# A change to a kernel

A Trainium2 kernel in Tile. Each change is traced through the code before it is run; then its result is given, and at the end why.

## The inputs

The reference program's inputs, by name, type and shape:

~~~text
x: float32 [4, 64, 64, 96]
L0_conv_in_proj_w: float32 [384, 96]
L0_conv_conv_w: float32 [192, 1, 3, 3]
L0_conv_conv_b: float32 [192]
L0_conv_x_proj_weight: float32 [4, 38, 192]
L0_conv_dt_projs_weight: float32 [4, 192, 6]
L0_conv_dt_projs_bias: float32 [4, 192]
L0_conv_A_logs: float32 [768, 16]
L0_conv_Ds: float32 [768]
L0_conv_out_norm_w: float32 [192]
L0_conv_out_norm_b: float32 [192]
L0_conv_out_proj_w: float32 [96, 192]
L1_conv_in_proj_w: float32 [384, 96]
L1_conv_conv_w: float32 [192, 1, 3, 3]
L1_conv_conv_b: float32 [192]
L1_conv_x_proj_weight: float32 [4, 38, 192]
L1_conv_dt_projs_weight: float32 [4, 192, 6]
L1_conv_dt_projs_bias: float32 [4, 192]
L1_conv_A_logs: float32 [768, 16]
L1_conv_Ds: float32 [768]
L1_conv_out_norm_g: float32 [192]
L1_conv_out_norm_b: float32 [192]
L1_conv_out_proj_w: float32 [96, 192]
L2_attn_Wqkv: float32 [96, 288]
L2_attn_bqkv: float32 [288]
L2_attn_Wff: float32 [96, 96]
L2_attn_bff: float32 [96]
L2_ffn_W1: float32 [384, 96]
L2_ffn_b1: float32 [384]
L2_ffn_W2: float32 [96, 384]
L2_ffn_b2: float32 [96]
L3_attn_Wqkv: float32 [96, 288]
L3_attn_bqkv: float32 [288]
L3_attn_Wff: float32 [96, 96]
L3_attn_bff: float32 [96]
L3_ffn_W1: float32 [384, 96]
L3_ffn_b1: float32 [384]
L3_ffn_W2: float32 [96, 384]
L3_ffn_b2: float32 [96]
~~~

## The kernel

This version passes the check below. Parts that the changes do not touch are left out, as marked.

~~~python
from contextlib import ExitStack
import concourse.bass as bass
import concourse.tile as tile
from concourse import mybir
from concourse._compat import with_exitstack
from concourse.masks import make_identity
F32 = mybir.dt.float32
BF16 = mybir.dt.bfloat16
F16 = mybir.dt.float16
E5M2 = mybir.dt.float8e5
AF = mybir.ActivationFunctionType
ALU = mybir.AluOpType
PSUM = bass.MemoryType.PSUM
DRAM = bass.MemoryType.DRAM
NB = 4
HW = 64
L = HW * HW
C = 96
DI = 192
D0 = 128
D1 = DI - D0
NS = 16
R = 6
K = 4
NP = 32 * 3
ND = 2 * 2 * NS
NC = ND + 2 * R
BR = slice(2 * NS, ND)
T = 1024
NG = 2
LAG = 3
OWN, SHARED = "VAVAVAVGVAVAVAVG", "VVVGVAVGVVVGVAVG"
NT = L // 128
HID = 4 * C
EPS = 1e-5
P_CONV, P_CB, P_A, P_DTB, P_D = 0, 9, 10, 10 + K * NS, 14 + K * NS
P_ALL = 18 + K * NS
class InOrder:
    def __init__(self, tc):
        for name in ("tensor", "vector", "scalar", "gpsimd"):
            setattr(self, name, InOrderEngine(tc, getattr(tc.nc, name)))
        self.sync = tc.nc.sync
class InOrderEngine:
    def __init__(self, tc, engine):
        self.tc, self.engine = tc, engine
    def __getattr__(self, op):
        def traced(*args, **kwargs):
            return self.tc.keep_in_program_order(getattr(self.engine, op)(*args, **kwargs))
        return traced
def rstd_of(nc, pool, var, shape, tag, half):
    ve = pool.tile(shape, F32, name=f"{tag}_ve")
    nc.vector.tensor_scalar(ve, var, EPS, None, ALU.add)
    rs = pool.tile(shape, F32, name=f"{tag}_rs")
    nc.gpsimd.tensor_tensor(rs, ve, half, ALU.pow)
    return rs
def scan_layer(tc, cst, ident, half, x_src, x_dst, zg, w):
    nc = tc.nc
    with ExitStack() as layer:
        pw = layer.enter_context(tc.tile_pool(name="s_w", bufs=1))
        pu = layer.enter_context(tc.tile_pool(name="s_u", bufs=1))
        py = layer.enter_context(tc.tile_pool(name="s_y", bufs=2, space=DRAM))
        par = pw.tile([128, 2, P_ALL], F32, name="par")
        nc.sync.dma_start(out=par, in_=w["par"].rearrange("s p c -> p s c"))
        wi = pw.tile([C, 2 * DI], F32, name="wi")
        nc.sync.dma_start(out=wi, in_=w["wi"])
        amat = pw.tile([128, 2, K * NS], F32, name="amat")
        nc.scalar.activation(amat, par[:, :, P_A : P_A + K * NS], AF.Exp)
        nc.vector.tensor_scalar(amat, amat, -1.0, None, ALU.mult)
        dsum = pw.tile([128, 2, 1], F32, name="dsum")
        nc.vector.tensor_reduce(dsum, par[:, :, P_D : P_D + K], mybir.AxisListType.X, ALU.add)
        for pr in range(NB // 2):
            u = [pu.tile([128, L], F32, name=f"u{j}", tag=f"u{j}") for j in range(3)]
            y = py.tile([2, L, DI], F32, name="y")
            scan_inputs(tc, cst, ident, half, x_src, zg, par, wi, pr, u)
            scan_pair(tc, cst, ident, par, amat, dsum, w, u, y)
            scan_outputs(tc, ident, half, x_src, x_dst, zg, w, pr, y)
def scan_inputs(tc, cst, ident, half, x_src, zg, par, wi, pr, u):
    nc = tc.nc
    with ExitStack() as stage:
        pa = stage.enter_context(tc.tile_pool(name="a", bufs=1))
        p2 = stage.enter_context(tc.tile_pool(name="a2", bufs=3))
        pp = stage.enter_context(tc.tile_pool(name="a_ps", bufs=2, space=PSUM))
        diag = pa.tile([128, 2, 9, 128], F32, name="diag")
        for s in range(2):
            for tap in range(9):
                eng = nc.vector if tap % 2 else nc.gpsimd
                eng.tensor_scalar(diag[:, s, tap], ident, par[:, s, P_CONV + tap : P_CONV + tap + 1], None, ALU.mult)
        def padded(name):
            img = pa.tile([128, HW + 2, HW + 2], F32, name=name, tag=name)
            nc.gpsimd.memset(img[:, 0], 0.0)
            nc.gpsimd.memset(img[:, HW + 1], 0.0)
            nc.gpsimd.memset(img[:, 1 : HW + 1, 0:1], 0.0)
            nc.gpsimd.memset(img[:, 1 : HW + 1, HW + 1 : HW + 2], 0.0)
            return img
        def conv(img, s, out):
            for c in range(8):
                ps = pp.tile([128, 8, HW], F32, name="cps", tag="mm", bufs=4)
                for tap in range(9):
                    dy, dx = divmod(tap, 3)
                    nc.tensor.matmul(
                        ps,
                        diag[:, s, tap],
                        img[:, 8 * c + dy : 8 * c + dy + 8, dx : dx + HW],
                        start=(tap == 0),
                        stop=(tap == 8),
                    )
                nc.scalar.activation(
                    out[:, 512 * c : 512 * c + 512],
                    ps.rearrange("p h w -> p (h w)"),
                    AF.Silu,
                    bias=par[:, s, P_CB : P_CB + 1],
                )
        both = padded("img_both")
        for i in range(2):
            b = 2 * pr + i
            xn = pa.tile([C, L], F32, name="xn", tag="xn")
            stats = p2.tile([C, 8, 6], F32, name="stats")
            for g in range(8):
                xt = p2.tile([128, 4, C], F32, name="xt")
                at = b * L + g * 512
                nc.sync.dma_start(out=xt, in_=x_src[at : at + 512, :].rearrange("(j p) c -> p j c", p=128))
                ps = pp.tile([C, 512], F32, name="tps", tag="tp")
                for j in range(4):
                    nc.tensor.transpose(ps[:, 128 * j : 128 * j + 128], xt[:, j], ident)
                nc.scalar.copy(xn[:, 512 * g : 512 * g + 512], ps)
                nc.vector.bn_stats(stats[:, g], ps)
            mv = p2.tile([C, 2], F32, name="mv")
            nc.vector.bn_aggr(mv, stats.rearrange("c g s -> c (g s)"))
            gm = pp.tile([C, 1], F32, name="gm", tag="tp")
            nc.tensor.matmul(gm, cst["group"], mv[:, 0:1], start=True, stop=True)
            mean = p2.tile([C, 1], F32, name="mean")
            nc.vector.tensor_copy(mean, gm)
            dev = p2.tile([C, 1], F32, name="dev")
            nc.vector.tensor_tensor(dev, mv[:, 0:1], mean, ALU.subtract)
            spread = p2.tile([C, 1], F32, name="spread")
            nc.vector.scalar_tensor_tensor(spread, dev, dev, mv[:, 1:2], ALU.mult, ALU.add)
            gv = pp.tile([C, 1], F32, name="gv", tag="tp")
            nc.tensor.matmul(gv, cst["group"], spread, start=True, stop=True)
            rs = rstd_of(nc, p2, gv, [C, 1], "gn", half[:C, 0:1])
            for g in range(4):
                cols = slice(1024 * g, 1024 * g + 1024)
                nc.vector.tensor_scalar(xn[:, cols], xn[:, cols], mean, rs, ALU.subtract, ALU.mult)
            own = padded("img_own")
            for c in range(8):
                rows = slice(1 + 8 * c, 9 + 8 * c)
                ps = pp.tile([128, 8, HW], F32, name="ips", tag="mm", bufs=4)
                nc.tensor.matmul(ps, wi[:, :D0], xn[:, 512 * c : 512 * c + 512], start=True, stop=True)
                nc.vector.tensor_copy(own[:, rows, 1 : HW + 1], ps)
                half_rows = slice(D1 * i, D1 * i + D1)
                ps = pp.tile([128, 8, HW], F32, name="ips", tag="mm", bufs=4)
                nc.tensor.matmul(ps[half_rows], wi[:, D0:DI], xn[:, 512 * c : 512 * c + 512], start=True, stop=True)
                nc.vector.tensor_copy(both[half_rows, rows, 1 : HW + 1], ps[half_rows])
            for g in range(8):
                zs = p2.tile([128, 4, DI], F32, name="zs")
                for h in range(2):
                    ps = pp.tile([128, 2, DI], F32, name="zps", tag="z")
                    for j in range(2):
                        at = 512 * g + 256 * h + 128 * j
                        nc.tensor.matmul(ps[:, j], xn[:, at : at + 128], wi[:, DI:], start=True, stop=True)
                    nc.scalar.activation(zs[:, 2 * h : 2 * h + 2], ps, AF.Silu)
                nc.scalar.dma_start(out=zg[b, g], in_=zs)
            conv(own, 0, u[i])
        conv(both, 1, u[2])
def scan_pair(tc, cst, ident, par, amat, dsum, w, u, y):
    nc = InOrder(tc)
    with ExitStack() as stage:
        pk = stage.enter_context(tc.tile_pool(name="b_k", bufs=2))
        p1 = stage.enter_context(tc.tile_pool(name="b_1", bufs=1))
        p2 = stage.enter_context(tc.tile_pool(name="b_2", bufs=2))
        pm = stage.enter_context(tc.tile_pool(name="b_ps", bufs=1, space=PSUM))
        pd = stage.enter_context(tc.tile_pool(name="b_d", bufs=2, space=DRAM))
        sel = p1.tile([NP, NS, 256], BF16, name="sel")
        nc.sync.dma_start(out=sel, in_=cst["sel"])
        def part(t, tr, c):
            v = t.rearrange("p (h w) -> p w h", w=HW) if tr else t.rearrange("p (h w) -> p h w", w=HW)
            return v[:, 16 * c : 16 * c + 16]
        weights = {}
        def load_weights(k):
            wx = pk.tile([128, 3, NC], F32, name="wx")
            nc.sync.dma_start(out=wx, in_=w["wx"][k])
            wdt = pk.tile([NC, 3, 128], F32, name="wdt")
            nc.sync.dma_start(out=wdt, in_=w["wdt"][k])
            weights[k] = wx, wdt
        def project(k, uv):
            wx = weights[k][0]
            bparts = p2.tile([NP, T], BF16, name="bparts")
            cdt = p2.tile([NC, T], F32, name="cdt")
            crow = pd.tile([ND, T], F32, name="crow")
            bt = p2.tile([128, T // 128, 2 * NS], F32, name="bt")
            projected.append((uv, bparts, crow, cdt, bt))
            for hf, places in enumerate((((0, 6), (0, 8)), ((0, 14), (1, 0)))):
                yield places[0]
                ps = pm.tile([NC, 512], F32, name="xps", tag="m")
# ... lines 194 to 199 left out
            ps = pm.tile([128, T // 128, 2 * NS], F32, name="btps", tag="m")
# ... lines 201 to 204 left out
            rest = p2.tile([ND, T], F32, name="rest", bufs=1)
            mid = p2.tile([ND, T], BF16, name="mid", bufs=1)
# ... lines 207 to 215 left out
        def discretise(k, j, uv, cdt):
            wdt = weights[k][1]
            bias = par[:, j // 2, P_DTB + k : P_DTB + k + 1]
            delta = p2.tile([128, T], F32, name="delta")
            du = p2.tile([128, T], F32, name="du")
            dut = p2.tile([128, T // 128, 128], F32, name="dut")
            made.append((delta, du, dut))
            yield 2
            ps = pm.tile([128, T], F32, name="dps", tag="m")
# ... lines 225 to 234 left out
            ps = pm.tile([128, T // 128, 128], F32, name="dups", tag="m")
# ... lines 236 to 239 left out
            yield None
        def spread(to, crow, j, row):
            for i in range(2) if j == 2 else (j,):
                half = to[D1 * i : D1 * i + D1] if j == 2 else to
                at = row + NS * i
                nc.sync.dma_start(out=half, in_=crow[at : at + to.shape[1]].partition_broadcast(D1 if j == 2 else 128))
        steps = [(k, ci, j) for k in range(K) for ci in range(L // T) for j in range(3)]
        projected, made = [], []
        def chunk_of(k, ci):
            return k % 2 == 1, L // T - 1 - ci if k >= 2 else ci
        def begin_project(k, ci):
            tr, c = chunk_of(k, ci)
            return project(k, [part(t, tr, c) for t in u])
        def begin_discretise(at):
            k, _, j = steps[at]
            uv, _, _, cdt, _ = projected[at // 3]
            return discretise(k, j, uv, cdt)
        def drive(pieces, place):
            while pieces and pieces[0] == place:
                pieces[0] = next(pieces[1])
        groups = [(at, n) for at in range(len(steps)) for n in range(0, NS, NG)]
        of = (0, 128, 64)
        def maker(g, i):
            at, n0 = groups[g]
            return (SHARED if steps[at][2] == 2 else OWN)[n0 + i]
        def exp_of(out, g, i):
            at, n0 = groups[g]
            k, _, j = steps[at]
            col = k * NS + n0 + i
            nc.scalar.activation(out, made[at][0], AF.Exp, scale=amat[:, j // 2, col : col + 1])
        def start_ahead(g):
            at, n0 = groups[g]
            das, xs = {}, {}
            for i in range(NG):
                if maker(g, i) == "A":
                    xs[i] = outer(g, i)
                if maker(g, i) != "G":
                    das[i] = p2.tile([128, T], F32, name="da", bufs=4)
                    exp_of(das[i], g, i)
            return das, xs
        def outer(g, i):
            at, n0 = groups[g]
            j = steps[at][2]
            dut, bt = made[at][2], projected[at // 3][4]
            x = p2.tile([128, T // 128, 128], F32, name="x")
            for t in range(T // 128):
                for im, cols in ((0, slice(0, D1)), (1, slice(D1, 128))) if j == 2 else ((j, slice(0, 128)),):
                    col = NS * im + n0 + i
                    nc.scalar.mul(x[:, t, cols], dut[:, t, cols], bt[:, t, col : col + 1])
            return x
        def start_cb(g):
            at, n0 = groups[g]
            cb = p2.tile([128, NG, T], F32, name="cb")
            spread(cb, projected[at // 3][2], steps[at][2], n0)
            return cb
        bbs = {}
        def start_bb(g):
            at, n0 = groups[g]
            for i in range(NG):
                if maker(g, i) == "G":
                    bbs[g, i] = p2.tile([128, 1, T], F32, name="bb", bufs=1)
                    spread(bbs[g, i], projected[at // 3][2], steps[at][2], 2 * NS + n0 + i)
        def start_dbu(g):
            out = {}
            for i in range(NG):
                if (g, i) in bbs:
                    out[i] = p2.tile([128, T], F32, name="dbu", bufs=1)
                    nc.gpsimd.tensor_tensor(out[i], made[groups[g][0]][1], bbs.pop((g, i))[:, 0], ALU.mult)
            return out
        def start_bp(g, i, xs):
            at, n0 = groups[g]
            _, _, j = steps[at]
            bp = pm.tile([128, T], F32, name="bp", bufs=2)
# ... lines 313 to 328 left out
        sums, kept = {}, {}
        def add_up(g, i, h):
            at, n0 = groups[g]
            n = n0 + i
            if n == 0:
                sums[at] = yp = pm.tile([128, T // 128, 128], F32, name="yp")
                if at in skips:
                    onto_time(yp, skips.pop(at), True, False)
                else:
                    before = kept.pop(at)
                    for t in range(0, T // 128, 4):
                        nc.tensor.matmul(yp[:, t : t + 4], ident, before[:, t : t + 4], start=True, stop=False)
            onto_time(sums[at], h[:, i], False, n == NS - 1)
        def onto_time(yp, v, first, final):
            for t in range(T // 128):
                nc.tensor.matmul(
                    yp[:, t],
                    v[:, 128 * t : 128 * t + 128],
                    ident,
                    start=first and t % 4 == 0,
                    stop=final and t % 4 == 3,
                    is_transpose=True,
                )
        skips = {}
        def start_skip(at):
            k, _, j = steps[at]
            if k == 0:
                skips[at] = p2.tile([128, T], F32, name="skip", bufs=1)
                nc.scalar.mul(
                    skips[at].rearrange("p (a b) -> p a b", b=HW), projected[at // 3][0][j], dsum[:, j // 2]
                )
        def places(at, tile_):
            k, ci, j = steps[at]
            tr, c = chunk_of(k, ci)
            for i in range(2) if j == 2 else (j,):
                to, cols = (slice(D0, DI), slice(D1 * i, D1 * i + D1)) if j == 2 else (slice(0, D0), slice(0, D0))
                if tr:
                    v = y[i].rearrange("(h w) d -> h w d", w=HW)
                    for a in range(2):
                        yield tile_[HW * a : HW * a + HW, :, cols], v[:, 16 * c + a : 16 * c + 16 : 2, to]
                else:
                    v = y[i, T * c : T * c + T, to]
                    yield tile_[:, :, cols], v.rearrange("(t p) d -> p t d", p=128)
        def load_kept(at):
            if steps[at][0]:
                kept[at] = p2.tile([128, T // 128, 128], F32, name="kept", bufs=1)
                for tile_, there in places(at, kept[at]):
                    nc.sync.dma_start(out=tile_, in_=there)
        def finish_sum(at):
            tile_ = p2.tile([128, T // 128, 128], F32, name="ysum", bufs=1)
            nc.scalar.copy(tile_, sums.pop(at))
            for tile_, there in places(at, tile_):
                nc.sync.dma_start(out=there, in_=tile_)
        load_weights(0)
        for _ in begin_project(0, 0):
            pass
        for _ in begin_discretise(0):
# ... lines 386 to 390 left out
        def sum_of(g):
            for i in range(NG):
                add_up(g, i, hs[g])
            del hs[g]
        def begun(pieces):
            return [next(pieces), pieces]
        for g, (at, n0) in enumerate(groups):
            k, ci, j = steps[at]
            rev, first, final = k >= 2, ci == 0, ci == L // T - 1
            if n0 == 0:
                if first and j == 0:
                    last = [pk.tile([128, NS], F32, name=f"last{i}", tag=f"last{i}") for i in range(3)]
# ... lines 403 to 419 left out
            hs[g] = h = p2.tile([128, NG, T], F32, name="h", bufs=LAG + 1)
            du = made[at][1]
            for i in range(NG):
                if maker(g, i) == "V":
                    nc.vector.tensor_tensor(bps[i], du, bps[i], ALU.mult)
            way = slice(None, None, -1) if rev else slice(None)
            for i in range(NG):
                nc.vector.tensor_tensor_scan(
                    h[:, i, way],
                    (da[i] if i in da else bps[i])[:, way],
                    (bps[i] if i in da else dbu[i])[:, way],
                    0.0 if first else last[j][:, n0 + i : n0 + i + 1],
                    ALU.mult,
                    ALU.add,
                )
            drive(discretising, n0)
            if n0 == NG * (LAG - 1) and at > 0:
                finish_sum(at - 1)
            drive(projecting, (j, n0))
            if not final:
                nc.gpsimd.tensor_copy(last[j][:, n0 : n0 + NG], h[:, :, 0] if rev else h[:, :, T - 1])
            for i in range(NG):
                nc.gpsimd.tensor_tensor(h[:, i], h[:, i], cb[:, i], ALU.mult)
        for g in range(len(groups) - LAG, len(groups)):
            sum_of(g)
        finish_sum(len(steps) - 1)
def scan_outputs(tc, ident, half, x_src, x_dst, zg, w, pr, y):
    nc = tc.nc
    with ExitStack() as stage:
        pc = stage.enter_context(tc.tile_pool(name="c", bufs=1))
        p2 = stage.enter_context(tc.tile_pool(name="c2", bufs=3))
        pp = stage.enter_context(tc.tile_pool(name="c_ps", bufs=2, space=PSUM))
        wo = pc.tile([C, 2, C], F32, name="wo")
        nc.sync.dma_start(out=wo, in_=w["wo"])
        norm = pc.tile([128, 2, DI], F32, name="norm")
        nc.sync.dma_start(out=norm, in_=w["norm"].partition_broadcast(128))
        for g in range(NT // 2):
            zs = p2.tile([128, 2, 2, DI], F32, name="zs")
            xr = p2.tile([128, 2, 2, C], F32, name="xr")
            for i in range(2):
                b = 2 * pr + i
                nc.sync.dma_start(out=zs[:, :, i], in_=zg[b, g // 2, :, 2 * (g % 2) : 2 * (g % 2) + 2])
                at = b * L + 256 * g
                nc.sync.dma_start(out=xr[:, :, i], in_=x_src[at : at + 256, :].rearrange("(t p) c -> p t c", p=128))
            ys = p2.tile([128, 2, 2, DI], F32, name="ys")
            for i in range(2):
                at = 256 * g
                nc.sync.dma_start(out=ys[:, :, i], in_=y[i, at : at + 256].rearrange("(t p) d -> p t d", p=128))
            stats = p2.tile([128, 2, 2, 6], F32, name="ystats")
            mv = p2.tile([128, 2, 2, 2], F32, name="ymv")
            for t in range(2):
                for i in range(2):
                    nc.vector.bn_stats(stats[:, t, i], ys[:, t, i])
                    nc.vector.bn_aggr(mv[:, t, i], stats[:, t, i])
            rs = rstd_of(nc, p2, mv[:, :, :, 1], [128, 2, 2], "ln", half[:, 0:4].rearrange("p (t i) -> p t i", i=2))
            yn = p2.tile([128, 2, 2, DI], F32, name="yn")
            for t in range(2):
                for i in range(2):
                    nc.vector.tensor_scalar(
                        yn[:, t, i], ys[:, t, i], mv[:, t, i, 0:1], rs[:, t, i : i + 1], ALU.subtract, ALU.mult
                    )
            ynf = yn.rearrange("p t i d -> p (t i) d")
            for e, eng in ((0, nc.vector), (1, nc.gpsimd)):
                row = norm[:, e : e + 1].to_broadcast([128, 4, DI])
                eng.tensor_tensor(ynf, ynf, row, ALU.add if e else ALU.mult)
            nc.gpsimd.tensor_tensor(yn, yn, zs, ALU.mult)
            po = pp.tile([128, 2, 2, C], F32, name="po")
            for t in range(2):
                pt = pp.tile([C, 2, 2, 128], F32, name="pt")
                for i in range(2):
                    for q in range(2):
                        nc.tensor.transpose(pt[:, i, q], yn[:, t, i, C * q : C * q + C], ident)
                gt = p2.tile([C, 2, 2, 128], F32, name="gt")
                nc.scalar.copy(gt, pt)
                for i in range(2):
                    for q in range(2):
                        nc.tensor.matmul(po[:, t, i], gt[:, i, q], wo[:, q], start=(q == 0), stop=(q == 1))
            xo = p2.tile([128, 2, 2, C], F32, name="xo")
            nc.vector.tensor_tensor(xo, xr, po, ALU.add)
            for i in range(2):
                at = (2 * pr + i) * L + 256 * g
                nc.gpsimd.dma_start(out=x_dst[at : at + 256, :].rearrange("(t p) c -> p t c", p=128), in_=xo[:, :, i])
def token_norm(nc, pool, pp, ident, half, t, out):
    stats = pool.tile([128, NT, 6], F32, name="tstats")
    mv = pool.tile([128, NT, 2], F32, name="tmv")
    for j in range(NT):
        nc.vector.bn_stats(stats[:, j], t[:, j])
        nc.vector.bn_aggr(mv[:, j], stats[:, j])
    rs = rstd_of(nc, pool, mv[:, :, 1], [128, NT], "tn", half)
    tn = pool.tile([128, NT, C], F32, name="tn")
    for j in range(NT):
        eng = nc.gpsimd if j % 4 == 3 else nc.vector
        eng.tensor_scalar(tn[:, j], t[:, j], mv[:, j, 0:1], rs[:, j : j + 1], ALU.subtract, ALU.mult)
    for g in range(NT // 4):
        ps = pp.tile([C, 512], F32, name="tnps", tag="tp")
        for j in range(4):
            nc.tensor.transpose(ps[:, 128 * j : 128 * j + 128], tn[:, 4 * g + j], ident)
        nc.scalar.activation(out[:C, 512 * g : 512 * g + 512], ps, AF.Copy, saturate=False)
def attention(tc, cst, ident, half, tok, w):
    nc = tc.nc
    with ExitStack() as stage:
        p1 = stage.enter_context(tc.tile_pool(name="t1", bufs=1))
        p2 = stage.enter_context(tc.tile_pool(name="t2", bufs=2))
        pp = stage.enter_context(tc.tile_pool(name="t_ps", bufs=2, space=PSUM))
        wqkv = p1.tile([C + 1, 3 * C], F32, name="wqkv")
        nc.sync.dma_start(out=wqkv[:C], in_=w["Wqkv"])
        nc.sync.dma_start(out=wqkv[C : C + 1], in_=w["bqkv"].unsqueeze(0))
        wff = p1.tile([C, C], F32, name="wff")
        nc.sync.dma_start(out=wff, in_=w["Wff"])
        for b in range(NB):
            t = tok[b]
            tnt = p2.tile([C + 1, L], F32, name="tnt")
            nc.gpsimd.memset(tnt[C : C + 1], 1.0)
            token_norm(nc, p2, pp, ident, half, t, tnt)
            qt = p2.tile([C + 1, L], F32, name="qt")
            nc.gpsimd.memset(qt[C : C + 1], 1.0)
            for c in range(L // 512):
                cols = slice(512 * c, 512 * c + 512)
                ps = pp.tile([C, 512], F32, name="qps", tag="mm")
                nc.tensor.matmul(ps, wqkv[:, :C], tnt[:, cols], start=True, stop=True)
                nc.scalar.copy(qt[:C, cols], ps)
            vk = pp.tile([C, C], F32, name="vk", tag="vk", bufs=1)
            for g in range(NT // 2):
                ps = pp.tile([128, 2, 2 * C], F32, name="kvps", tag="mm")
# ... lines 544 to 546 left out
                kv = p2.tile([128, 2, 2 * C], F32, name="kv", bufs=3)
# ... lines 548 to 556 left out
            heads = p2.tile([C, C], F32, name="heads")
            nc.vector.tensor_tensor(heads, cst["heads"], vk, ALU.mult)
            ps = pp.tile([C, C], F32, name="wps", tag="vk", bufs=1)
            nc.tensor.matmul(ps, heads, wff, start=True, stop=True)
            wq = p2.tile([C + 1, C], F32, name="wq")
            nc.sync.dma_start(out=wq[C : C + 1], in_=w["bff"].unsqueeze(0))
            nc.vector.tensor_copy(wq[:C], ps)
            for g in range(NT // 4):
                po = pp.tile([128, 4, C], F32, name="ops", tag="o")
# ... lines 566 to 570 left out
def ffn(tc, ident, half, tok, w, out=None):
    nc = tc.nc
    NH = HID // 128
    with ExitStack() as stage:
        p1 = stage.enter_context(tc.tile_pool(name="f1", bufs=1))
        p2 = stage.enter_context(tc.tile_pool(name="f2", bufs=2))
        pp = stage.enter_context(tc.tile_pool(name="f_ps", bufs=2, space=PSUM))
        def quantised(shape, src, name, back=False):
            raw = p1.tile(shape, F32, name=name)
            nc.sync.dma_start(out=raw, in_=src)
            q = p1.tile(shape, E5M2, name=name + "q")
            nc.vector.tensor_copy(q, raw, saturate=False)
            if back:
                nc.vector.tensor_copy(raw, q)
                return raw
            return q
# ... lines 587 to 590 left out
        for b in range(NB):
            t = tok[b]
            xq = p2.tile([C, L], E5M2, name="xq")
            token_norm(nc, p2, pp, ident, half, t, xq)
            for c in range(L // 512):
                cols = slice(512 * c, 512 * c + 512)
                hq = p2.tile([128, NH, 512], E5M2, name="hq")
                for k in range(NH):
                    ps = pp.tile([128, 512], F32, name="hps", tag="mm", bufs=3)
                    nc.tensor.matmul(ps, w1[:, 128 * k : 128 * k + 128], xq[:, cols], start=True, stop=True)
                    h = p2.tile([128, 512], F16, name="h16")
                    nc.scalar.copy(h, ps)
                    hb = p2.tile([128, 512], F16, name="hb16")
                    nc.vector.tensor_scalar(hb, h, b1[:, k : k + 1], 0.0, ALU.add, ALU.max)
                    nc.gpsimd.tensor_copy(hq[:, k], hb, saturate=False)
                po = pp.tile([128, 4, C], F32, name="ops", tag="o")
                for j in range(4):
                    for k in range(NH):
                        nc.tensor.matmul(
                            po[:, j], hq[:, k, 128 * j : 128 * j + 128], w2[:, k], start=(k == 0), stop=(k == NH - 1)
                        )
                o = p2.tile([128, 4, C], F16, name="o16")
                nc.scalar.copy(o, po)
                ob = p2.tile([128, 4, C], F16, name="ob16")
                nc.vector.tensor_tensor(ob, o, b2.to_broadcast([128, 4, C]), ALU.add)
                tg = t[:, 4 * c : 4 * c + 4]
                nc.vector.tensor_tensor(tg, tg, ob, ALU.add)
            if out is not None:
                nc.sync.dma_start(out=out[b * L : (b + 1) * L, :].rearrange("(p j) c -> p j c", j=NT), in_=t)
@with_exitstack
def hybrid_kernel(ctx: ExitStack, tc: tile.TileContext, a):
    nc = tc.nc
    cpool = ctx.enter_context(tc.tile_pool(name="const", bufs=1))
    dram = ctx.enter_context(tc.tile_pool(name="dram", bufs=1, space=DRAM))
    ident = cpool.tile([128, 128], F32, name="ident")
    make_identity(nc, ident)
    half = cpool.tile([128, NT], F32, name="half")
    nc.vector.memset(half, -0.5)
    cst = {"sel": a["c_sel"]}
    for name in ("group", "heads"):
        cst[name] = cpool.tile([C, C], F32, name=name)
        nc.sync.dma_start(out=cst[name], in_=a[f"c_{name}"])
    x = a["x"]
    for n in range(2):
        x_next = dram.tile([NB * L, C], F32, name=f"x{n + 1}")
        zg = dram.tile([NB, 8, 128, 4, DI], F32, name=f"zg{n}")
        w = {k: a[f"l{n}_{k}"] for k in ("par", "wi", "wx", "wdt", "norm", "wo")}
        scan_layer(tc, cst, ident, half, x, x_next, zg, w)
        x = x_next
    ptok = ctx.enter_context(tc.tile_pool(name="tok", bufs=1))
    tok = []
    for b in range(NB):
        tok.append(ptok.tile([128, NT, C], F32, name=f"tok{b}"))
        nc.sync.dma_start(out=tok[b], in_=x[b * L : (b + 1) * L, :].rearrange("(p j) c -> p j c", j=NT))
    for n in (2, 3):
        attention(tc, cst, ident, half, tok, {k: a[f"l{n}_{k}"] for k in ("Wqkv", "bqkv", "Wff", "bff")})
        ffn(tc, ident, half, tok, {k: a[f"l{n}_{k}"] for k in ("W1", "b1", "W2", "b2")}, a["out"] if n == 3 else None)
def constants():
    import ml_dtypes
    import numpy as np
    sel = np.zeros((3, 2, NS, NS, 2, 128), ml_dtypes.bfloat16)
    for n in range(NS):
        for i in range(2):
            sel[:, i, n, n, i] = 1
    at = np.arange(C)
    group = np.where(at[:, None] // 3 == at[None] // 3, np.float32(1) / np.float32(3), np.float32(0))
    heads = np.where(at[:, None] // 16 == at[None] // 16, np.float32(0.25), np.float32(0))
    return {
        "c_sel": sel.reshape(NP, NS, 256),
        "c_group": group.astype(np.float32),
        "c_heads": heads.astype(np.float32),
    }
def scan_weights(inputs, n, norm):
    import numpy as np
    def get(name):
        return np.asarray(inputs[f"L{n}_conv_{name}"])
    def rows(v):
        return np.stack([v[:D0], np.concatenate([v[D0:], v[D0:]])])
    def per_direction(v):
        return np.moveaxis(v.reshape(K, DI, -1), 0, 1).reshape(DI, -1)
    par = np.concatenate(
        [
            get("conv_w").reshape(DI, 9),
            get("conv_b").reshape(DI, 1),
            per_direction(get("A_logs")),
            per_direction(get("dt_projs_bias")),
            per_direction(get("Ds")),
        ],
        axis=1,
    )
    xp = np.swapaxes(get("x_proj_weight"), 1, 2)
    dt = np.swapaxes(get("dt_projs_weight"), 1, 2)
    wx = np.zeros((K, 128, 3, NC), np.float32)
    wdt = np.zeros((K, NC, 3, 128), np.float32)
    for i in range(2):
        at = slice(D1 * i, D1 * i + D1)
        ranks = slice(ND + R * i, ND + R * i + R)
        for tile_, to, of in ((i, slice(0, D0), slice(0, D0)), (2, at, slice(D0, DI))):
            for s, cols in ((0, slice(R + NS, None)), (1, slice(R, R + NS))):
                col = 2 * NS * s + NS * i
                wx[:, to, tile_, col : col + NS] = xp[:, of, cols]
            col = ND + R * i
            wx[:, to, tile_, col : col + R] = xp[:, of, :R]
            wdt[:, ranks, tile_, to] = dt[:, :, of]
    return {
        f"l{n}_par": rows(par),
        f"l{n}_wi": get("in_proj_w").T,
        f"l{n}_wx": wx,
        f"l{n}_wdt": wdt,
        f"l{n}_norm": np.stack([get(norm), get("out_norm_b")]),
        f"l{n}_wo": np.moveaxis(get("out_proj_w").T.reshape(2, C, C), 0, 1),
    }
def kernel_arrays(inputs):
    import numpy as np
    arrays = {"x": np.asarray(inputs["x"]).reshape(NB * L, C), **constants()}
    arrays |= scan_weights(inputs, 0, "out_norm_w") | scan_weights(inputs, 1, "out_norm_g")
    for n in (2, 3):
        for name in ("Wqkv", "bqkv", "Wff", "bff"):
            arrays[f"l{n}_{name}"] = np.asarray(inputs[f"L{n}_attn_{name}"])
        arrays[f"l{n}_W1"] = np.asarray(inputs[f"L{n}_ffn_W1"]).T
        arrays[f"l{n}_b1"] = np.asarray(inputs[f"L{n}_ffn_b1"]).reshape(HID // 128, 128).T
        arrays[f"l{n}_W2"] = np.asarray(inputs[f"L{n}_ffn_W2"]).T
        arrays[f"l{n}_b2"] = np.asarray(inputs[f"L{n}_ffn_b2"])
    return {name: np.ascontiguousarray(v) for name, v in arrays.items()}
def kernel(**inputs):
    import concourse.bacc as bacc
    from concourse.bass_utils import run_bass_kernel_spmd
    nc = bacc.Bacc("TRN2", target_bir_lowering=False, num_devices=1)
    arrays, args = {}, {}
    for name, v in kernel_arrays(inputs).items():
        arrays[f"in_{name}"] = v
        args[name] = nc.dram_tensor(f"in_{name}", v.shape, mybir.dt.from_np(v.dtype), kind="ExternalInput").ap()
    args["out"] = nc.dram_tensor("out_0", (NB * L, C), F32, kind="ExternalOutput").ap()
    with tile.TileContext(nc) as tc:
        hybrid_kernel(tc, args)
    r = run_bass_kernel_spmd(nc, [arrays], core_ids=[0])
    return r.results[0]["out_0"].reshape(NB, HW, HW, C)
~~~

## The check

Each version is built for the chip and then run in the instruction-level simulator with its race detector on. The run must end, and the outputs must be finite and agree with the reference within bounds. A version can fail by a data race, a semaphore race, a deadlock, NaN or inf, wrong values, a read of memory that it has not written, or a refusal by the build. The simulator fills memory that was never written with NaN and refuses most reads of bytes that still belong to an earlier tile. Tile gives a tile its slot at its first write; tiles of one tag take their slots in the order in which the code first writes them, while other ready work may be reordered; a deadlock over slots is found when the kernel is built. The race detector takes semaphore waits and drains, with what follows from them, as order. Queue order serves between TensorE's matmuls and transposes, except in the row-tile case below; on another engine it does not order a compute instruction's write after an earlier compute instruction's read, whatever the distance. It also counts as data races, when nothing orders them, two engines on one PSUM bank and 32-partition quadrant, reads included; two matmuls from different row tiles of one tiling mode into one bank and quadrant; and two Pool instructions in which different Q7 cores both read or both write the same 16 partitions, the cores being counted from each operand's start partition. A wait on an engine's compute instruction covers its earlier compute instructions. Most reads of SBUF or PSUM bytes last written under another tensor's name are refused, padding included.

## Change 1, to the kernel above

~~~diff
--- before.py
+++ after.py
@@ -34,7 +34,8 @@
 HID = 4 * C
 EPS = 1e-5
 P_CONV, P_CB, P_A, P_DTB, P_D = 0, 9, 10, 10 + K * NS, 14 + K * NS
-P_ALL = 18 + K * NS
+P_NW, P_NB = 18 + K * NS, 19 + K * NS
+P_ALL = 20 + K * NS
 class InOrder:
     def __init__(self, tc):
         for name in ("tensor", "vector", "scalar", "gpsimd"):
@@ -61,8 +62,11 @@
         py = layer.enter_context(tc.tile_pool(name="s_y", bufs=2, space=DRAM))
         par = pw.tile([128, 2, P_ALL], F32, name="par")
         nc.sync.dma_start(out=par, in_=w["par"].rearrange("s p c -> p s c"))
-        wi = pw.tile([C, 2 * DI], F32, name="wi")
-        nc.sync.dma_start(out=wi, in_=w["wi"])
+        wi = pw.tile([C, 2, 2 * DI], F32, name="wi")
+        nc.sync.dma_start(out=wi, in_=w["wi"].rearrange("i c d -> c i d"))
+        diag = pw.tile([128, 9, 128], F32, name="diag")
+        for tap in range(9):
+            nc.vector.tensor_scalar(diag[:, tap], ident, par[:, 0, P_CONV + tap : P_CONV + tap + 1], None, ALU.mult)
         amat = pw.tile([128, 2, K * NS], F32, name="amat")
         nc.scalar.activation(amat, par[:, :, P_A : P_A + K * NS], AF.Exp)
         nc.vector.tensor_scalar(amat, amat, -1.0, None, ALU.mult)
@@ -71,49 +75,58 @@
         for pr in range(NB // 2):
             u = [pu.tile([128, L], F32, name=f"u{j}", tag=f"u{j}") for j in range(3)]
             y = py.tile([2, L, DI], F32, name="y")
-            scan_inputs(tc, cst, ident, half, x_src, zg, par, wi, pr, u)
+            scan_inputs(tc, cst, ident, half, x_src, zg[pr], par, wi, diag, pr, u)
             scan_pair(tc, cst, ident, par, amat, dsum, w, u, y)
-            scan_outputs(tc, ident, half, x_src, x_dst, zg, w, pr, y)
-def scan_inputs(tc, cst, ident, half, x_src, zg, par, wi, pr, u):
+            scan_outputs(tc, ident, half, x_src, x_dst, zg[pr], par, w, pr, y)
+def scan_inputs(tc, cst, ident, half, x_src, zg, par, wi, diag, pr, u):
     nc = tc.nc
     with ExitStack() as stage:
         pa = stage.enter_context(tc.tile_pool(name="a", bufs=1))
         p2 = stage.enter_context(tc.tile_pool(name="a2", bufs=3))
         pp = stage.enter_context(tc.tile_pool(name="a_ps", bufs=2, space=PSUM))
-        diag = pa.tile([128, 2, 9, 128], F32, name="diag")
-        for s in range(2):
-            for tap in range(9):
-                eng = nc.vector if tap % 2 else nc.gpsimd
-                eng.tensor_scalar(diag[:, s, tap], ident, par[:, s, P_CONV + tap : P_CONV + tap + 1], None, ALU.mult)
-        def padded(name):
-            img = pa.tile([128, HW + 2, HW + 2], F32, name=name, tag=name)
-            nc.gpsimd.memset(img[:, 0], 0.0)
-            nc.gpsimd.memset(img[:, HW + 1], 0.0)
+        imgs = []
+        for j in range(3):
+            img = pa.tile([128, HW + 2, HW + 2], F32, name=f"img{j}", tag=f"img{j}")
+            nc.vector.memset(img[:, 0], 0.0)
+            nc.vector.memset(img[:, HW + 1], 0.0)
             nc.gpsimd.memset(img[:, 1 : HW + 1, 0:1], 0.0)
             nc.gpsimd.memset(img[:, 1 : HW + 1, HW + 1 : HW + 2], 0.0)
-            return img
-        def conv(img, s, out):
-            for c in range(8):
-                ps = pp.tile([128, 8, HW], F32, name="cps", tag="mm", bufs=4)
-                for tap in range(9):
-                    dy, dx = divmod(tap, 3)
-                    nc.tensor.matmul(
-                        ps,
-                        diag[:, s, tap],
-                        img[:, 8 * c + dy : 8 * c + dy + 8, dx : dx + HW],
-                        start=(tap == 0),
-                        stop=(tap == 8),
-                    )
-                nc.scalar.activation(
-                    out[:, 512 * c : 512 * c + 512],
-                    ps.rearrange("p h w -> p (h w)"),
-                    AF.Silu,
-                    bias=par[:, s, P_CB : P_CB + 1],
+            imgs.append(img)
+        def silu_of(j, c, n, src, bias):
+            cols = slice(HW * c, HW * (c + n))
+            nc.scalar.activation(u[j][:, cols], u[j][:, cols] if src is None else src, AF.Silu, bias=bias)
+        def taps():
+            return [(tap, *divmod(tap, 3)) for tap in range(9)]
+        def conv_product(j, c):
+            ps = pp.tile([128, 8, HW], F32, name="cps", tag="mm", bufs=5)
+            for tap, dy, dx in taps():
+                rows = slice(c + dy, c + dy + 8)
+                nc.tensor.matmul(
+                    ps, diag[:, tap], imgs[j][:, rows, dx : dx + HW], start=(tap == 0), stop=(tap == 8)
                 )
-        both = padded("img_both")
+            bias = par[:, j // 2, P_CB : P_CB + 1]
+            silu_of(j, c, 8, ps.rearrange("p h w -> p (h w)"), bias)
+        def conv_chain(j, c, n, split):
+            s = j // 2
+            to = u[j].rearrange("p (h w) -> p h w", w=HW)[:, c : c + n]
+            bias = par[:, s, P_CB : P_CB + 1]
+            for tap, dy, dx in taps():
+                v = imgs[j][:, c + dy : c + dy + n, dx : dx + HW]
+                weight = par[:, s, P_CONV + tap : P_CONV + tap + 1]
+                if tap == 0 and split:
+                    nc.scalar.activation(to, v, AF.Identity, bias=bias, scale=weight)
+                elif tap == 0:
+                    nc.vector.tensor_scalar(to, v, weight, bias, ALU.mult, ALU.add)
+                elif split:
+                    term = p2.tile([128, n, HW], F32, name="term")
+                    nc.scalar.mul(term, v, weight)
+                    nc.gpsimd.tensor_tensor(to, to, term, ALU.add)
+                else:
+                    nc.vector.scalar_tensor_tensor(to, v, weight, to, ALU.mult, ALU.add)
+            silu_of(j, c, n, None, 0.0)
         for i in range(2):
             b = 2 * pr + i
-            xn = pa.tile([C, L], F32, name="xn", tag="xn")
+            xn = pa.tile([C, L], F32, name="xn", tag=f"xn{i}")
             stats = p2.tile([C, 8, 6], F32, name="stats")
             for g in range(8):
                 xt = p2.tile([128, 4, C], F32, name="xt")
@@ -137,30 +150,34 @@
             gv = pp.tile([C, 1], F32, name="gv", tag="tp")
             nc.tensor.matmul(gv, cst["group"], spread, start=True, stop=True)
             rs = rstd_of(nc, p2, gv, [C, 1], "gn", half[:C, 0:1])
-            for g in range(4):
-                cols = slice(1024 * g, 1024 * g + 1024)
+            mine, other = slice(D1 * i, D1 * i + D1), slice(D1 - D1 * i, 128 - D1 * i)
+            for c in range(8):
+                cols = slice(512 * c, 512 * c + 512)
                 nc.vector.tensor_scalar(xn[:, cols], xn[:, cols], mean, rs, ALU.subtract, ALU.mult)
-            own = padded("img_own")
-            for c in range(8):
                 rows = slice(1 + 8 * c, 9 + 8 * c)
-                ps = pp.tile([128, 8, HW], F32, name="ips", tag="mm", bufs=4)
-                nc.tensor.matmul(ps, wi[:, :D0], xn[:, 512 * c : 512 * c + 512], start=True, stop=True)
-                nc.vector.tensor_copy(own[:, rows, 1 : HW + 1], ps)
-                half_rows = slice(D1 * i, D1 * i + D1)
-                ps = pp.tile([128, 8, HW], F32, name="ips", tag="mm", bufs=4)
-                nc.tensor.matmul(ps[half_rows], wi[:, D0:DI], xn[:, 512 * c : 512 * c + 512], start=True, stop=True)
-                nc.vector.tensor_copy(both[half_rows, rows, 1 : HW + 1], ps[half_rows])
-            for g in range(8):
-                zs = p2.tile([128, 4, DI], F32, name="zs")
-                for h in range(2):
-                    ps = pp.tile([128, 2, DI], F32, name="zps", tag="z")
-                    for j in range(2):
-                        at = 512 * g + 256 * h + 128 * j
-                        nc.tensor.matmul(ps[:, j], xn[:, at : at + 128], wi[:, DI:], start=True, stop=True)
-                    nc.scalar.activation(zs[:, 2 * h : 2 * h + 2], ps, AF.Silu)
-                nc.scalar.dma_start(out=zg[b, g], in_=zs)
-            conv(own, 0, u[i])
-        conv(both, 1, u[2])
+                pss = []
+                for q in range(3):
+                    ps = pp.tile([128, 8, HW], F32, name=f"ips{q}", tag="mm", bufs=5)
+                    nc.tensor.matmul(ps, wi[:, i, 128 * q : 128 * q + 128], xn[:, cols], start=True, stop=True)
+                    pss.append(ps)
+                nc.scalar.copy(imgs[i][:, rows, 1 : HW + 1], pss[0])
+                nc.scalar.copy(imgs[2][mine, rows, 1 : HW + 1], pss[1][mine])
+                zs = p2.tile([128, 2, 512], F32, name="zs")
+                flat = [ps.rearrange("p h w -> p (h w)") for ps in pss]
+                nc.scalar.activation(zs[other, 0], flat[1][other], AF.Silu)
+                nc.scalar.activation(zs[:, 1], flat[2], AF.Silu)
+                nc.sync.dma_start(out=zg[i, :, cols], in_=zs[:, 1])
+                nc.sync.dma_start(out=zg[2, mine, cols], in_=zs[other, 0])
+            if i == 0:
+                for c in range(0, 48, 16):
+                    conv_chain(0, c, 16, False)
+                conv_chain(0, 48, 16, True)
+        for c in range(0, 48, 8):
+            conv_product(1, c)
+        conv_chain(1, 48, 16, True)
+        for c in range(0, 48, 16):
+            conv_chain(2, c, 16, False)
+        conv_chain(2, 48, 16, True)
 def scan_pair(tc, cst, ident, par, amat, dsum, w, u, y):
     nc = InOrder(tc)
     with ExitStack() as stage:
@@ -443,62 +460,75 @@
         for g in range(len(groups) - LAG, len(groups)):
             sum_of(g)
         finish_sum(len(steps) - 1)
-def scan_outputs(tc, ident, half, x_src, x_dst, zg, w, pr, y):
+def scan_outputs(tc, ident, half, x_src, x_dst, zg, par, w, pr, y):
     nc = tc.nc
     with ExitStack() as stage:
         pc = stage.enter_context(tc.tile_pool(name="c", bufs=1))
-        p2 = stage.enter_context(tc.tile_pool(name="c2", bufs=3))
+        p2 = stage.enter_context(tc.tile_pool(name="c2", bufs=4))
         pp = stage.enter_context(tc.tile_pool(name="c_ps", bufs=2, space=PSUM))
-        wo = pc.tile([C, 2, C], F32, name="wo")
-        nc.sync.dma_start(out=wo, in_=w["wo"])
-        norm = pc.tile([128, 2, DI], F32, name="norm")
-        nc.sync.dma_start(out=norm, in_=w["norm"].partition_broadcast(128))
+        wo = pc.tile([128, 3, C], F32, name="wo")
+        nc.sync.dma_start(out=wo, in_=w["wo"].rearrange("s p c -> p s c"))
         for g in range(NT // 2):
-            zs = p2.tile([128, 2, 2, DI], F32, name="zs")
+            at = 256 * g
+            zt = p2.tile([128, 3, 256], F32, name="zt")
+            nc.sync.dma_start(out=zt, in_=zg[:, :, at : at + 256].rearrange("j p t -> p j t"))
             xr = p2.tile([128, 2, 2, C], F32, name="xr")
+            ys = p2.tile([128, 2, 3 * 128], F32, name="ys")
+            for i, to, of in (
+                (0, slice(0, DI), slice(0, DI)),
+                (1, slice(DI, 256), slice(D0, DI)),
+                (1, slice(256, 384), slice(0, D0)),
+            ):
+                nc.sync.dma_start(
+                    out=ys[:, :, to], in_=y[i, at : at + 256, of].rearrange("(t p) d -> p t d", p=128)
+                )
             for i in range(2):
-                b = 2 * pr + i
-                nc.sync.dma_start(out=zs[:, :, i], in_=zg[b, g // 2, :, 2 * (g % 2) : 2 * (g % 2) + 2])
-                at = b * L + 256 * g
-                nc.sync.dma_start(out=xr[:, :, i], in_=x_src[at : at + 256, :].rearrange("(t p) c -> p t c", p=128))
-            ys = p2.tile([128, 2, 2, DI], F32, name="ys")
-            for i in range(2):
-                at = 256 * g
-                nc.sync.dma_start(out=ys[:, :, i], in_=y[i, at : at + 256].rearrange("(t p) d -> p t d", p=128))
+                there = (2 * pr + i) * L + at
+                nc.sync.dma_start(
+                    out=xr[:, :, i], in_=x_src[there : there + 256, :].rearrange("(t p) c -> p t c", p=128)
+                )
             stats = p2.tile([128, 2, 2, 6], F32, name="ystats")
             mv = p2.tile([128, 2, 2, 2], F32, name="ymv")
             for t in range(2):
                 for i in range(2):
-                    nc.vector.bn_stats(stats[:, t, i], ys[:, t, i])
+                    nc.vector.bn_stats(stats[:, t, i], ys[:, t, DI * i : DI * i + DI])
                     nc.vector.bn_aggr(mv[:, t, i], stats[:, t, i])
             rs = rstd_of(nc, p2, mv[:, :, :, 1], [128, 2, 2], "ln", half[:, 0:4].rearrange("p (t i) -> p t i", i=2))
-            yn = p2.tile([128, 2, 2, DI], F32, name="yn")
+            shift = p2.tile([128, 2, 2], F32, name="shift")
+            nc.vector.scalar_tensor_tensor(shift, mv[:, :, :, 0], -1.0, rs, ALU.mult, ALU.mult)
+            yn = p2.tile([128, 2, 3 * 128], F32, name="yn")
             for t in range(2):
                 for i in range(2):
-                    nc.vector.tensor_scalar(
-                        yn[:, t, i], ys[:, t, i], mv[:, t, i, 0:1], rs[:, t, i : i + 1], ALU.subtract, ALU.mult
+                    cols = slice(DI * i, DI * i + DI)
+                    nc.scalar.activation(
+                        yn[:, t, cols], ys[:, t, cols], AF.Identity, bias=shift[:, t, i : i + 1], scale=rs[:, t, i : i + 1]
                     )
-            ynf = yn.rearrange("p t i d -> p (t i) d")
-            for e, eng in ((0, nc.vector), (1, nc.gpsimd)):
-                row = norm[:, e : e + 1].to_broadcast([128, 4, DI])
-                eng.tensor_tensor(ynf, ynf, row, ALU.add if e else ALU.mult)
-            nc.gpsimd.tensor_tensor(yn, yn, zs, ALU.mult)
+            pt = pp.tile([128, 3, 2, 128], F32, name="pt")
+            for j, first in enumerate((0, 256, 128)):
+                for t in range(2):
+                    nc.tensor.transpose(pt[:, j, t], yn[:, t, first : first + 128], ident)
+            gt = p2.tile([128, 3, 2, 128], F32, name="gt")
+            for s, js in ((0, slice(0, 2)), (1, slice(2, 3))):
+                nc.scalar.activation(
+                    gt[:, js],
+                    pt[:, js],
+                    AF.Identity,
+                    bias=par[:, s, P_NB : P_NB + 1],
+                    scale=par[:, s, P_NW : P_NW + 1],
+                )
+            nc.vector.tensor_tensor(gt, gt, zt.rearrange("p j (t q) -> p j t q", q=128), ALU.mult)
             po = pp.tile([128, 2, 2, C], F32, name="po")
             for t in range(2):
-                pt = pp.tile([C, 2, 2, 128], F32, name="pt")
                 for i in range(2):
-                    for q in range(2):
-                        nc.tensor.transpose(pt[:, i, q], yn[:, t, i, C * q : C * q + C], ident)
-                gt = p2.tile([C, 2, 2, 128], F32, name="gt")
-                nc.scalar.copy(gt, pt)
-                for i in range(2):
-                    for q in range(2):
-                        nc.tensor.matmul(po[:, t, i], gt[:, i, q], wo[:, q], start=(q == 0), stop=(q == 1))
+                    nc.tensor.matmul(po[:, t, i], gt[:, i, t], wo[:, 0], start=True, stop=False)
+                    nc.tensor.matmul(po[:, t, i], gt[:, 2, t], wo[:, 1 + i], start=False, stop=True)
             xo = p2.tile([128, 2, 2, C], F32, name="xo")
             nc.vector.tensor_tensor(xo, xr, po, ALU.add)
             for i in range(2):
-                at = (2 * pr + i) * L + 256 * g
-                nc.gpsimd.dma_start(out=x_dst[at : at + 256, :].rearrange("(t p) c -> p t c", p=128), in_=xo[:, :, i])
+                there = (2 * pr + i) * L + at
+                nc.sync.dma_start(
+                    out=x_dst[there : there + 256, :].rearrange("(t p) c -> p t c", p=128), in_=xo[:, :, i]
+                )
 def token_norm(nc, pool, pp, ident, half, t, out):
     stats = pool.tile([128, NT, 6], F32, name="tstats")
     mv = pool.tile([128, NT, 2], F32, name="tmv")
@@ -633,8 +663,8 @@
     x = a["x"]
     for n in range(2):
         x_next = dram.tile([NB * L, C], F32, name=f"x{n + 1}")
-        zg = dram.tile([NB, 8, 128, 4, DI], F32, name=f"zg{n}")
-        w = {k: a[f"l{n}_{k}"] for k in ("par", "wi", "wx", "wdt", "norm", "wo")}
+        zg = [dram.tile([3, 128, L], F32, name=f"zg{n}{pr}") for pr in range(NB // 2)]
+        w = {k: a[f"l{n}_{k}"] for k in ("par", "wi", "wx", "wdt", "wo")}
         scan_layer(tc, cst, ident, half, x, x_next, zg, w)
         x = x_next
     ptok = ctx.enter_context(tc.tile_pool(name="tok", bufs=1))
@@ -675,6 +705,8 @@
             per_direction(get("A_logs")),
             per_direction(get("dt_projs_bias")),
             per_direction(get("Ds")),
+            get(norm).reshape(DI, 1),
+            get("out_norm_b").reshape(DI, 1),
         ],
         axis=1,
     )
@@ -692,13 +724,18 @@
             col = ND + R * i
             wx[:, to, tile_, col : col + R] = xp[:, of, :R]
             wdt[:, ranks, tile_, to] = dt[:, :, of]
+    wi = get("in_proj_w").T
+    own, last, gate, gate_last = np.split(wi, (D0, DI, DI + D0), axis=1)
+    out = get("out_proj_w").T
+    blank = np.zeros_like(out[D0:])
+    wo = np.stack([out[:D0], np.concatenate([out[D0:], blank]), np.concatenate([blank, out[D0:]])])
+    wi = np.stack([np.concatenate(v, axis=1) for v in ((own, last, gate_last, gate), (own, gate_last, last, gate))])
     return {
         f"l{n}_par": rows(par),
-        f"l{n}_wi": get("in_proj_w").T,
+        f"l{n}_wi": wi,
         f"l{n}_wx": wx,
         f"l{n}_wdt": wdt,
-        f"l{n}_norm": np.stack([get(norm), get("out_norm_b")]),
-        f"l{n}_wo": np.moveaxis(get("out_proj_w").T.reshape(2, C, C), 0, 1),
+        f"l{n}_wo": wo,
     }
 def kernel_arrays(inputs):
     import numpy as np
~~~

### Trace

1. Hunks, in the diff's order.
- Constants: `P_NW`=82, `P_NB`=83, `P_ALL`=84.
- `scan_layer`: `wi` becomes [96,2,384]. `diag` [128,9,128] moves into the layer pool `s_w`.
- `scan_inputs` head: three SBUF tags `img0..2`, PSUM tag `mm` with 5 slots, `conv_product`, `conv_chain`, tag `term`, tags `xn0`/`xn1`.
- `scan_inputs` body: three matmuls per chunk, `zs` [128,2,512], channel-major stores to `zg`, a new split of the convolution.
- `scan_outputs`: new `wo`, `zt`, `ys`, `shift`, `yn`, `pt`, `gt`; `bufs=4`; the store moves to `nc.sync`.
- `hybrid_kernel`: one `zg` [3,128,L] per pair; `norm` is dropped.
- Host: two more `par` columns; `wi` and `wo` are restacked.

2. Does `par` match? The columns are 9+1+64+4+4+1+1 = 84. `dsum` reads 78:82, so the norm columns stay out of it. `rows` gives s=0 channels 0:128 and s=1 channels 128:192 twice.

3. Does `wi` match `mine`/`other`? The split at (128,192,320) gives own, last, gate, gate_last.
- i=0, `(own, last, gate_last, gate)`: block q=1 has last on partitions 0:64 and gate_last on 64:128. `mine`=0:64, `other`=64:128.
- i=1, `(own, gate_last, last, gate)`: `mine`=64:128, `other`=`slice(0, 64)`.

Both agree. The ScalarE copy and Silu keep input and output on the same partitions. The shift from `other` to `mine` is done by the DMA into DRAM `zg[2, mine, cols]`.

4. Unwritten reads.
- `zs[mine, 0]` is never written; the DMAs read only `zs[:, 1]` and `zs[other, 0]`.
- Each `img` has rows 0 and 65 set in full and columns 0 and 65 set on rows 1:65. The interior rows run 1:9 (c=0), 33:41 (c=4), 57:65 (c=7).
- `imgs[2]` gets 0:64 at i=0 and 64:128 at i=1; the `conv_chain(2, …)` calls follow the loop.
- The deepest read is rows `c + dy + n` = 48+2+16 = 66, the tile's extent.
- `zg[0]`, `zg[1]` and both halves of `zg[2]` are written over 8×512 columns under the name that `zt` reads.

5. Is `u` covered? j=0: 0,16,32,48 with n=16. j=1: products at 0,8,…,40, then a chain over 48:64. j=2: as j=0. Tap 0 overwrites `to` with v·weight+bias, without reading it; taps 1–8 add. `silu_of(j, c, n, None, 0.0)` covers columns 64c:64(c+n) and does not add the bias again. `conv_product` runs only with j=1, s=0, which is the `par[:, 0, …]` that built `diag`.

6. Engines and order in the chains. The GpSimd add reads `to` and `term`, both SBUF and both from partition 0, so each Q7 core keeps its 16 partitions. The column memsets start at 0 too. The VectorE `scalar_tensor_tensor` has `v`, `weight` and `to` at partition 0, with two free dims. The two pointer scalars of the tap-0 `tensor_scalar` are both fp32. Consecutive taps are read-after-write on one tile range, for which Tile emits the waits. `scan_inputs` holds no manual semaphore, so the removed blocks took none with them.

7. Can slots deadlock? `pss` holds 3 of 5 `mm` slots, and its readers need only `img` and a `zs` slot. A `zs` slot is freed by two DMAs into DRAM. Term 3 takes the slot of term 0, whose add depends only on tap 0. No reader waits on a later tile of its own tag.

8. PSUM.
- `scan_inputs`: `tp` 2 + `mm` 5 = 7 of 8 banks; `z` is gone. Each `ips` is 2048 B, one bank, and only ScalarE reads it.
- `scan_outputs`: `pt` is 3072 B, 2 banks × 2, plus `po` 1536 B × 2, for 6 banks.
- The transposes sit at byte 0, 512, …, 2560, each 512 B, and none crosses 2048. `pt[:, 0:2]` is bank 0 and `pt[:, 2:3]` bank 1. All matmuls start at row 0, so no row tiles differ.

9. Can a `start=True` in `po` clear an open group? The Trainium skill, "PSUM — Partial Sum Buffer", states that such a matmul clears the written-bits of the whole bank and that matmuls run in program order. The code writes (0,0) start, stop, then (0,1) start, stop, and so on. An interleaving would need Tile to reorder matmuls into one bank of one tile. All eight read `gt` after the single `tensor_tensor(gt, gt, zt…)` and the single `wo` load, so they are ready together. A finished group loses bits but not data.

10. Output layout. `ys` columns: 0:192 image 0, 192:256 image 1 last, 256:384 image 1 own; widths 192, 64 and 128 match `of`. Statistics over 192:384 cover image 1 permuted, which leaves mean and variance alone. `yn` = ys·rs − mean·rs. The transposes take `first`=0 (image 0 own), 256 (image 1 own), and 128 (last of image 0, then of image 1), the same order as `zg`'s j. The token is `at + 128t + p` in `ys`, `zt` and `xr` (g=15: 3840:4096). `wo[:, 1]` = [last, blank] selects image 0 and `wo[:, 2]` image 1. Weight, bias, then gate is the earlier order.

11. SBUF in the rewritten stages. `scan_inputs`: `u` 49152, images 52272, `xn` 32768, `term` 12288, `zs` 12288, `xt` 4608, layer and constants about 10300, roughly 175000 B. `scan_outputs`: 4×15360 plus `u`. Both are far below about 208 KiB (224−16 KiB).

12. SBUF in `scan_pair`, which now also carries `diag` and the larger `wi`, about 6160 B more. Per partition:
- `b_2`: bparts 4096, cdt 8192, bt 2048, rest 4096, mid 2048, delta/du/dut 24576, da 16384, x 8192, cb 16384, bb/dbu/skip/kept/ysum 20480, h 32768 = 139264.
- `sel` 8192.
- `b_k`: wx 2×928, wdt 3072, last 384 = 5312.
- `u` 49152.
- `s_w`: 672+3072+4608+512+32 = 8896.
- `const`: 512+128+384+384 = 1408.

The sum is 212224 B, about 600 B under the limit of about 212,800 B. The `tok` pool opens after both scan layers. Parts of `project`, `discretise` and `start_bp` are left out, so only printed tiles are counted, and the Trainium skill gives the usable size only as about 208 KiB.

13. Weighing. No step reached a certain fault. The nearest possible one is a refusal for space in `scan_pair`, where the printed tiles leave about 600 B. Second comes a builder objection to a new operand form, though step 6 found the GpSimd and VectorE ones it looked at legal. The riskiest new access is the read of `zg[2]` against `pt[:, 2]`. It is closed by `out=zg[2, mine, cols], in_=zs[other, 0]` together with the two orders of `wi`. The version is expected to pass.

Verdict before the run: it passes the check (chance of passing: 69 in 100).

### Result

The version passed the check. It also gave the right result on a Trainium2 chip.

## Why change 1 passed

A near version failed with a data race:

~~~text
PsumBankConflict: PSUM bank conflict (core 0): PE WRITE(po_20077) and the earlier PE WRITE(po_20077) both use PSUM bank 4, partitions 0-31, and nothing orders them: the earlier instruction is PE instruction #10651 and engine PE is only synchronized with PE instructions through #10648. PSUM collision: two Tensor Engine matmuls from different row tiles (stationary operands at SBUF partitions 0 and 64, tiling mode 64x128) write the same PSUM bank quadrant (partitions 0-127 and 0-127) without ordering. The PE array runs different row tiles of one tiling mode concurrently; on trn2 this is NRT error 1004 (PSUM_COLLISION) at 4 or more fp32 columns per matmul and silently wrong sums at 1-2 columns.
[cut]
~~~

From that version to this one:

~~~diff
--- before.py
+++ after.py
@@ -467,5 +467,5 @@
         p2 = stage.enter_context(tc.tile_pool(name="c2", bufs=4))
         pp = stage.enter_context(tc.tile_pool(name="c_ps", bufs=2, space=PSUM))
-        wo = pc.tile([128, 2, C], F32, name="wo")
+        wo = pc.tile([128, 3, C], F32, name="wo")
         nc.sync.dma_start(out=wo, in_=w["wo"].rearrange("s p c -> p s c"))
         for g in range(NT // 2):
@@ -521,7 +521,6 @@
             for t in range(2):
                 for i in range(2):
-                    mine = slice(D1 * i, D1 * i + D1)
                     nc.tensor.matmul(po[:, t, i], gt[:, i, t], wo[:, 0], start=True, stop=False)
-                    nc.tensor.matmul(po[:, t, i], gt[mine, 2, t], wo[mine, 1], start=False, stop=True)
+                    nc.tensor.matmul(po[:, t, i], gt[:, 2, t], wo[:, 1 + i], start=False, stop=True)
             xo = p2.tile([128, 2, 2, C], F32, name="xo")
             nc.vector.tensor_tensor(xo, xr, po, ALU.add)
@@ -728,4 +727,7 @@
     wi = get("in_proj_w").T
     own, last, gate, gate_last = np.split(wi, (D0, DI, DI + D0), axis=1)
+    out = get("out_proj_w").T
+    blank = np.zeros_like(out[D0:])
+    wo = np.stack([out[:D0], np.concatenate([out[D0:], blank]), np.concatenate([blank, out[D0:]])])
     wi = np.stack([np.concatenate(v, axis=1) for v in ((own, last, gate_last, gate), (own, gate_last, last, gate))])
     return {
@@ -734,5 +736,5 @@
         f"l{n}_wx": wx,
         f"l{n}_wdt": wdt,
-        f"l{n}_wo": rows(get("out_proj_w").T),
+        f"l{n}_wo": wo,
     }
 def kernel_arrays(inputs):
~~~

The change holds at the output projection into `po`, where it could most easily have broken. That tile is 1536 B, so all four `po[:, t, i]` share one PSUM bank on partitions 0-127.

The rule comes from the message and from the Trainium skill, "PSUM — Partial Sum Buffer", which agree: matmuls from different row tiles of one tiling mode must not write one bank and quadrant unordered. Both give error 1004 at 4 or more fp32 columns, and each matmul here writes 96.

The near version used `gt[mine, 2, t]` and `wo[mine, 1]`, with `mine` 0:64 for i=0 and 64:128 for i=1. These match the message's "SBUF partitions 0 and 64, tiling mode 64x128". The message gives the tile as `po_20077` and both operands' start partitions; only these matmuls take 64 rows, so the pair is one such matmul of each image. Queue order does not serve across row tiles of one tiling mode in one bank and quadrant. That version on a chip: not run.

This version writes `nc.tensor.matmul(po[:, t, i], gt[:, 2, t], wo[:, 1 + i], start=False, stop=True)`. Both operands span 128 partitions from 0, so all eight matmuls of a trip use one row tile and queue order is enough. The `blank` halves of `wo` multiply the other image's 64 channels by zero, so no term is added or lost.

The trace in hindsight. Step 8 decided it: "All matmuls start at row 0, so no row tiles differ." Step 10 read the `blank` halves of `wo` as selecting an image, without linking them to that hazard. Step 13 ranked `zg[2]` as the riskiest access, while the near version broke at `po`.

Step 12's sum recounts to 212224 B, but it could not count the left-out lines of `project`, `discretise` and `start_bp` and it used an approximate limit; the build settles that `scan_pair` fits. Step 9 guessed that matmuls ready together keep the code's order; the right values show that no open group was cleared in this build. The doubt over new operand forms in step 13 is settled too, as step 6 had found for the ones it looked at.

To carry over. When a change packs two images into partition halves and several matmuls write one PSUM tile, check the start partition and height of each matmul's operands. Slices at 0 and 64 are different row tiles on one bank, while full-height operands with zero-padded weights stay in one row tile.
